# Two-hop graph aggregation plus graph convolution, pre-normalised, over 8192 nodes

A Trainium2 kernel in raw Bass, and a series of changes to it. Each change is traced through the code, then its result is given.

The adjacency is cut into 8 by 8 blocks of 1024 nodes, and the sync engine loads each block as eight 128-row slices into `ring` or, for a diagonal block of the first pass, into `diag`. The tensor engine multiplies these against features that the scalar engine stages from `cat`, and it accumulates in `main` and `odd`. A first pass over all 64 blocks gives the first hop, part of the second hop and the non-zero counts behind `degree`; a pass over 28 blocks finishes the second hop and begins the final layer, and a pass over 36 blocks finishes the final layer. The vector engine normalises, counts and adds the residuals, the gpsimd engine computes the powers of -0.5 and stores the output, and the scalar engine applies tanh and drains PSUM. Each engine runs its own instruction stream, and counting semaphores such as `ktile_read`, `dense_done`, `count_read` and `own_added` order them.

## The reference

~~~python
import numpy as np
import jax
import jax.numpy as jnp
def _softmax(x, axis=-1):
    return jax.nn.softmax(x, axis=axis)
def _gelu(x):
    return jax.nn.gelu(x, approximate=True)
def _silu(x):
    return jax.nn.silu(x)
def _sigmoid(x):
    return jax.nn.sigmoid(x)
def _layernorm(x, axis=-1, eps=1e-05):
    m = jnp.mean(x, axis=axis, keepdims=True)
    v = jnp.var(x, axis=axis, keepdims=True)
    return (x - m) / jnp.sqrt(v + eps)
def _scatter_add(tgt, idx, src, axis=0):
    return tgt.at[idx].add(src)
def _segment_sum(src, seg, n):
    return jax.ops.segment_sum(src, seg, n)
kernel_name = 'mk_adj_preln_d2_adj_r2_426c06'
def setup_inputs(seed: int=0):
    np.random.seed(seed)
    _w = jnp.asarray
    def _rec_inputs():
        import jax
        import jax.numpy as jnp
        _gk = jax.random.key(seed)
        x = -0.000929 + 1 * jax.random.normal(jax.random.fold_in(_gk, 1), (8192, 64), jnp.float32)
        _a = jax.random.bernoulli(jax.random.fold_in(_gk, 2), 0.000244141, (8192, 8192))
        _a = jnp.logical_or(_a, jnp.eye(8192, dtype=bool))
        _af = _a.astype(jnp.float32)
        _af = _af * jax.random.uniform(jax.random.fold_in(_gk, 3), (8192, 8192), jnp.float32, 0.05, 1)
        adj = _af
        return (x, adj)
    x, adj = _rec_inputs()
    def _L0_gnn_setup():
        import jax, jax.numpy as jnp
        import numpy as np
        HOP = 2
        N = 8192
        HIDDEN = 64
        key = jax.random.key(seed)
        k1, k2, k3 = jax.random.split(key, 3)
        user_embs = jax.random.normal(k1, (N, HIDDEN), dtype=jnp.float32)
        adj = jax.random.uniform(k2, (N, N), dtype=jnp.float32)
        limit = float(np.sqrt(6.0 / (2 * HIDDEN + HIDDEN)))
        W = jax.random.uniform(k3, (HOP, 2 * HIDDEN, HIDDEN), dtype=jnp.float32, minval=-limit, maxval=limit)
        return {'user_embs': user_embs, 'adj': adj, 'W': W}
    _L0_gnn_all = _L0_gnn_setup()
    _L0_gnn_in = {k: v for k, v in _L0_gnn_all.items() if k in ('W',)}
    del _L0_gnn_all
    def _L1_gnn_setup():
        import jax, jax.numpy as jnp
        import numpy as np
        N = 8192
        NFEAT = 64
        NHID = 64
        key = jax.random.key(seed)
        k1, k2, k3, k4 = jax.random.split(key, 4)
        x = jax.random.normal(k1, (N, NFEAT), dtype=jnp.float32)
        adj_matrix = jax.random.uniform(k2, (N, N), dtype=jnp.float32)
        degree_norm = jax.random.uniform(k3, (N, 1), dtype=jnp.float32)
        W = jax.random.normal(k4, (NFEAT, NHID), dtype=jnp.float32) / np.sqrt(NFEAT)
        b = jnp.zeros((NHID,), dtype=jnp.float32)
        return {'x': x, 'adj_matrix': adj_matrix, 'degree_norm': degree_norm, 'W': W, 'b': b}
    _L1_gnn_all = _L1_gnn_setup()
    _L1_gnn_in = {k: v for k, v in _L1_gnn_all.items() if k in ('W', 'b')}
    del _L1_gnn_all
    return {'x': x, 'adj': adj, 'L0_gnn_W': _L0_gnn_in['W'], 'L1_gnn_W': _L1_gnn_in['W'], 'L1_gnn_b': _L1_gnn_in['b']}
def reference(x, adj, L0_gnn_W, L1_gnn_W, L1_gnn_b):
    import jax
    import jax.numpy as jnp
    def _L0_gnn_ref(user_embs, adj, W):
        import jax, jax.numpy as jnp
        import numpy as np
        HOP = 2
        N = 8192
        HIDDEN = 64
        x = user_embs
        for k in range(HOP):
            agg = adj @ x
            x = jnp.tanh(jnp.concatenate([agg, x], axis=1) @ W[k])
        return x
    def _L1_gnn_ref(x, adj_matrix, degree_norm, W, b):
        import jax, jax.numpy as jnp
        import numpy as np
        N = 8192
        NFEAT = 64
        NHID = 64
        neighbor_sum = adj_matrix @ x
        sub = x - degree_norm * neighbor_sum
        h = sub @ W + b
        return jax.nn.relu(h)
    deg = jnp.maximum((adj != 0).astype(jnp.float32).sum(-1), 1.0)
    deg = deg ** (-0.5)
    h = jnp.maximum(_layernorm(x, axis=-1), 0.0)
    x = x + _L0_gnn_ref(h, adj, L0_gnn_W)
    h = jnp.maximum(_layernorm(x, axis=-1), 0.0)
    x = x + _L1_gnn_ref(h, adj, deg[..., None], L1_gnn_W, L1_gnn_b)
    return x
_drawn_inputs = setup_inputs
def setup_inputs(seed=0):
    import zlib
    import numpy as np
    out = dict(_drawn_inputs(seed))
    spreads = {'L1_gnn_b': (0.0, 0.1)}
    factors = {}
    for name, (base, spread) in spreads.items():
        noise = np.random.default_rng([zlib.crc32(name.encode()), seed]).standard_normal(out[name].shape)
        drawn = base * np.exp(spread * noise) if base else spread * noise
        out[name] = jnp.asarray(drawn.astype(out[name].dtype))
    for name, factor in factors.items():
        out[name] = (out[name] * factor).astype(out[name].dtype)
    return out
~~~

## The kernel

This version passes the check below.

~~~python
import concourse.bass as bass
from concourse import mybir
from contextlib import ExitStack
F32 = mybir.dt.float32
BF16 = mybir.dt.bfloat16
ALU = mybir.AluOpType
ACT = mybir.ActivationFunctionType
AX = mybir.AxisListType
P = 128
F = 64
BLK = 1024
KT = BLK // P
HALF = 512
EPS = 1e-5
def gnn_program(nc, x_d, adj_d, w0_d, w1_d, w3_d, b_d, out_d):
    NB = x_d.shape[1] // (KT * F)
    GW = KT * F
    COUNTS = 4 * NB + 1
    PASS2 = NB * NB
    PASS3 = PASS2 + NB * (NB - 1) // 2
    def block_at(row, j):
        return NB * row + j
    def block_at2(q, j, skipped=0):
        return PASS2 - skipped + ((q * (q - 1)) >> 1) + j
    def block_at3(t, j, skipped=0):
        before = (t * (2 * NB + 1 - t)) >> 1
        if not isinstance(t, int):
            before = before & (NB * NB - 1)
        return PASS3 - skipped + before + j
    def wrap(i):
        return i & (NB - 1)
    def settled(eng, value):
        return value if isinstance(value, int) else eng.snap(eng.to_reg(value))
    ctx = ExitStack()
    with ctx:
        def sb(name, shape, dt=F32):
            return ctx.enter_context(nc.sbuf_tensor(name, shape, dt))
        def pb(name, shape):
            return ctx.enter_context(nc.psum_tensor(name, shape, F32))
        def sem(name):
            return ctx.enter_context(nc.semaphore(name))
        ring = sb("ring", [P, KT, BLK])
        diag = sb("diag", [P, KT, BLK])
        cat = sb("cat", [P, NB * KT * 2 * F])
        feat = sb("feat", [P, NB * BLK])
        xres = sb("xres", [P, NB * GW])
        stage = [sb(f"stage{h}", [P, 4 * 2 * F]) for h in range(2)]
        act_out = sb("act_out", [P, GW])
        norm_out = sb("norm_out", [P, GW])
        cat_t = sb("cat_t", [P, BLK])
        agg_t = sb("agg_t", [P, BLK])
        centred = sb("centred", [P, GW])
        square = sb("square", [P, GW])
        total = sb("total", [P, KT])
        negmean = sb("negmean", [P, KT])
        sqsum = sb("sqsum", [P, KT])
        var = sb("var", [P, KT])
        rstd = sb("rstd", [P, KT])
        tally = sb("tally", [P, 2 * BLK], BF16)
        tally_out = sb("tally_out", [P, 2 * BLK], BF16)
        degree = sb("degree", [P, NB * KT])
        degree1 = sb("degree1", [P, NB * KT])
        invroot = sb("invroot", [P, NB * KT])
        neg_invroot = sb("neg_invroot", [P, NB * KT])
        minus_half = sb("minus_half", [P, NB * KT])
        w0x = sb("w0x", [P, F])
        w0a = sb("w0a", [F, F])
        w1x = sb("w1x", [P, F])
        w3 = sb("w3", [P, F])
        bias = sb("bias", [P, F])
        ident = sb("ident", [P, P])
        zeros = sb("zeros", [P, HALF], BF16)
        ones = sb("ones", [P, 1], BF16)
        main = pb("main", [P, BLK])
        odd = pb("odd", [P, BLK])
        own = pb("own", [P, BLK])
        dense = pb("dense", [P, HALF])
        turned = pb("turned", [P, HALF])
        ring_full = [sem(f"ring_full{s}") for s in range(KT)]
        diag_full = [sem(f"diag_full{c}") for c in range(KT // 2)]
        x_in = [sem(f"x_in{g}") for g in range(NB)]
        weights_in = sem("weights_in")
        out_stored = sem("out_stored")
        const_made = sem("const_made")
        cat_cleared = sem("cat_cleared")
        ktile_read = sem("ktile_read")
        dense_done = sem("dense_done")
        turned_done = sem("turned_done")
        own_done = sem("own_done")
        counts_done = sem("counts_done")
        staged = sem("staged")
        act_ready = sem("act_ready")
        x1_kept = sem("x1_kept")
        turned_kept = sem("turned_kept")
        drained1 = sem("drained1")
        cat_t_in = sem("cat_t_in")
        drained2 = sem("drained2")
        part_kept = sem("part_kept")
        h2_kept = sem("h2_kept")
        drained3 = sem("drained3")
        h_ready = sem("h_ready")
        norm_step = sem("norm_step")
        counted = sem("counted")
        count_read = sem("count_read")
        own_added = sem("own_added")
        part_cleared = sem("part_cleared")
        agg2_in = sem("agg2_in")
        y_ready = sem("y_ready")
        h2_ready = sem("h2_ready")
        degree_ready = sem("degree_ready")
        agg3_in = sem("agg3_in")
        out_step = sem("out_step")
        rstd_ready = sem("rstd_ready")
        invroot_ready = sem("invroot_ready")
        block = ctx.enter_context(nc.Block())
        def rows_of(buf, lo, hi, r):
            return buf[lo:hi, bass.ds(r * BLK, BLK)]
        def nodes_of(buf, r):
            return buf[:, bass.ds(r * GW, GW)].rearrange("p (k c) -> p k c", c=F)
        def cat_of(r, half):
            v = cat[:, bass.ds(r * KT * 2 * F, KT * 2 * F)].rearrange("p (k c) -> p k c", c=2 * F)
            return v[:, :, half * F:(half + 1) * F]
        def by_tile(buf):
            return buf[:, :].rearrange("p (k c) -> p k c", c=F)
        def spread(small):
            return small.unsqueeze(2).to_broadcast([P, KT, F])
        @block.sync
        def _(sp):
            def load(tile, s):
                sp.dma_start(ring[:, s, :], adj_d[tile]).then_inc(ring_full[s], 16)
            def load_block(row, col, block, steps=None):
                tile0, read0 = settled(sp, (row * NB + col) * KT), settled(sp, KT * block)
                for s in range(KT):
                    tile, read = settled(sp, tile0 + s), settled(sp, read0 + s + 1)
                    if steps is not None:
                        seen = settled(sp, steps + s // 2 + 1)
                        sp.wait_ge(counted, seen)
                    sp.wait_ge(ktile_read, read)
                    load(tile, s)
            def load_diag(row):
                first = row * (NB + 1) * KT
                if not isinstance(row, int):
                    first, free, seen = settled(sp, first), settled(sp, row), settled(sp, COUNTS * row)
                    sp.wait_ge(own_done, free)
                    sp.wait_ge(counted, seen)
                for c in range(KT // 2):
                    src = adj_d[bass.ds(first + 2 * c, 2)]
                    sp.dma_start(diag[:, 2 * c:2 * c + 2, :], src.rearrange("s p r -> p s r")).then_inc(diag_full[c], 16)
            def load_x(g):
                sp.dma_start(xres[:, g * GW:(g + 1) * GW], x_d[:, g * GW:(g + 1) * GW]).then_inc(x_in[g], 16)
            load_x(1)
            load_x(2 % NB)
            for s in range(KT):
                load(KT + s, s)
                if s < NB - 2:
                    load_x((s + 3) % NB)
            for dst, src in ((w0x[0:F, :], w0_d[F:2 * F, :]), (w0x[F:P, :], w0_d[0:F, :]), (w0a[:, :], w0_d[0:F, :]),
                             (w1x[0:F, :], w1_d[F:2 * F, :]), (w1x[F:P, :], w1_d[0:F, :]),
                             (w3[0:F, :], w3_d[:, :]), (w3[F:P, :], w3_d[:, :]),
                             (bias[:, :], b_d.partition_broadcast(P))):
                sp.dma_start(dst, src).then_inc(weights_in, 16)
            def ring_row(row):
                with sp.Fori(1, NB - 1) as j:
                    load_block(row, wrap(row + 1 + j), block_at(row, j) - 1, COUNTS * row + 1 + 4 * (j - 1))
            ring_row(0)
            load_diag(0)
            with sp.Fori(1, NB) as row:
                load_block(row, wrap(row + 1), block_at(row, 0) - 2, COUNTS * row - 8)
                ring_row(row)
                load_diag(row)
            load_block(NB - 2, NB - 1, PASS2 - 2, COUNTS * NB - 8)
            with sp.Fori(2, NB) as q:
                with sp.Fori(0, q) as j:
                    load_block(NB - 1 - q, NB - 1 - j, block_at2(q, j) - 1)
            with sp.Fori(0, NB) as t:
                with sp.Fori(0, NB - t) as j:
                    load_block(NB - 1 - t, wrap(NB - 1 - t - j), block_at3(t, j) - 1)
        @block.tensor
        def _(pe):
            def open_banks(bufs):
                for buf in bufs:
                    for hf in range(2):
                        nc.tensor.matmul(buf[:, hf * HALF:(hf + 1) * HALF], zeros[:, 0:P], zeros[:, :],
                                         start=True, stop=False, skip_group_check=True)
            def stream_block(g, tile_of, full, both):
                for pair in range(KT // 2):
                    st = stage[pair // 2]
                    if pair % 2 == 0:
                        pe.wait_ge(staged, 2 * g + pair // 2 + 1)
                    for s in (2 * pair, 2 * pair + 1):
                        full(s)
                        if both:
                            for hf in range(2):
                                mm = nc.tensor.matmul(main[:, hf * HALF:(hf + 1) * HALF],
                                                      st[:, (s % 4) * P:(s % 4 + 1) * P],
                                                      tile_of(s)[:, hf * HALF:(hf + 1) * HALF],
                                                      start=False, stop=False, skip_group_check=True)
                            mm.then_inc(ktile_read, 1)
                    if not both:
                        for hf in range(2):
                            for s in (2 * pair, 2 * pair + 1):
                                half = s % 2
                                mm = nc.tensor.matmul((main, odd)[half][half * F:(half + 1) * F, hf * HALF:(hf + 1) * HALF],
                                                      st[:, (s % 4) * P:(s % 4) * P + F],
                                                      tile_of(s)[:, hf * HALF:(hf + 1) * HALF],
                                                      start=False, stop=False, skip_group_check=True)
                                if hf == 1:
                                    mm.then_inc(ktile_read, 1)
            def stream_ring(g, n, both):
                stream_block(g, lambda s: ring[:, s, :],
                             lambda s: pe.wait_ge(ring_full[s], 16 * n + 16), both)
            def transposes(tiles):
                for k in range(KT):
                    lo = (k % 2) * F
                    mm = nc.tensor.matmul(turned[lo:lo + F, (k // 2) * P:(k // 2 + 1) * P], tiles(k), ident[:, :],
                                          start=True, stop=True, skip_group_check=True)
                mm.then_inc(turned_done, 1)
            def dense_product(terms, dst):
                for k in range(KT):
                    for i, (lhs, rhs) in enumerate(terms):
                        mm = nc.tensor.matmul(dst[:, k * F:(k + 1) * F], lhs[:, k * P:(k + 1) * P], rhs,
                                              start=(i == 0), stop=(i == len(terms) - 1), skip_group_check=True)
                return mm
            def own_tile(k):
                return act_out[:, k * F:(k + 1) * F]
            def x1_product(row):
                pe.wait_ge(turned_kept, 4 * row + 2)
                pe.wait_ge(count_read, row)
                dense_product([(cat_t[:, :], w0x[:, :]), (agg_t[0:F, :], w0a[:, :])], dense).then_inc(dense_done, 1)
            def own_block(row):
                pe.wait_ge(act_ready, row + 1)
                pe.wait_ge(turned_kept, 4 * row + 2)
                transposes(own_tile)
                pe.wait_ge(own_added, 2 * row)
                for pair in range(KT // 2):
                    for hf in range(2):
                        for half in range(2):
                            k = 2 * pair + half
                            mm = nc.tensor.matmul(own[half * F:(half + 1) * F, hf * HALF:(hf + 1) * HALF], own_tile(k),
                                                  diag[:, k, hf * HALF:(hf + 1) * HALF],
                                                  start=(pair == 0), stop=(pair == KT // 2 - 1), skip_group_check=True)
                mm.then_inc(own_done, 1)
                pe.wait_ge(counted, COUNTS * row + COUNTS)
                for k in range(KT):
                    for half in range(2):
                        lo = half * BLK + k * P
                        mm = nc.tensor.matmul(dense[:, k:k + 1], tally_out[:, lo:lo + P], ones[:, :],
                                              start=(half == 0), stop=(half == 1), skip_group_check=True)
                mm.then_inc(counts_done, 1)
            def diagonal(row):
                stream_block(block_at(row, NB - 1), lambda s: diag[:, s, :],
                             lambda s: pe.wait_ge(diag_full[s // 2], 16 * row + 16), False)
                pe.wait_ge(turned_kept, 4 * row)
                transposes(lambda k: stage[k // 4][:, (k % 4) * P:(k % 4) * P + F])
            def right_blocks(row):
                with pe.Fori(0, NB - 1 - row) as j:
                    stream_ring(block_at(row, j), (NB - 1) * row + j, False)
            pe.wait_ge(const_made, 4)
            open_banks((main, odd))
            right_blocks(0)
            diagonal(0)
            pe.wait_ge(weights_in, 8 * 16)
            with pe.Fori(1, NB) as row:
                pe.wait_ge(drained1, 3 * row)
                open_banks((main, odd))
                x1_product(row - 1)
                with pe.If(row < NB - 1):
                    right_blocks(row)
                own_block(row - 1)
                with pe.Fori(0, row) as col:
                    stream_ring((NB - 1) * row + NB - 1 + col, (NB - 2) * row + NB - 1 + col, True)
                diagonal(row)
            pe.wait_ge(drained1, 3 * NB)
            open_banks((main,))
            x1_product(NB - 1)
            own_block(NB - 1)
            def x2_product(q):
                pe.wait_ge(cat_t_in, q)
                pe.wait_ge(agg2_in, q)
                dense_product([(cat_t[:, :], w1x[:, :])], dense).then_inc(dense_done, 1)
            def h2_transposes(q):
                pe.wait_ge(h2_ready, q)
                pe.wait_ge(turned_kept, 4 * NB + 2 * (q - 1))
                transposes(lambda k: norm_out[:, k * F:(k + 1) * F])
            pe.wait_ge(count_read, NB)
            x2_product(1)
            h2_transposes(1)
            stream_ring(PASS2, PASS2 - NB, True)
            with pe.Fori(2, NB) as q:
                pe.wait_ge(drained2, q - 1)
                pe.wait_ge(agg2_in, q)
                open_banks((main,))
                x2_product(q)
                with pe.Fori(0, q - 1) as j:
                    stream_ring(block_at2(q, j), block_at2(q, j, NB), True)
                h2_transposes(q)
                stream_ring(block_at2(q, q - 1), block_at2(q, q - 1, NB), True)
            def out_product(t):
                pe.wait_ge(cat_t_in, NB + 1 + t)
                pe.wait_ge(drained3, t + 1)
                pe.wait_ge(agg3_in, t + 1)
                pe.wait_ge(out_step, 4 * t)
                dense_product([(cat_t[0:F, :], w3[0:F, :])], dense)
                dense_product([(agg_t[:, :], w3[:, :])], turned).then_inc(dense_done, 1)
            pe.wait_ge(drained2, NB - 1)
            pe.wait_ge(agg2_in, NB)
            open_banks((main, odd))
            x2_product(NB)
            with pe.Fori(0, NB) as j:
                stream_ring(block_at3(0, j), block_at3(0, j, NB), False)
            h2_transposes(NB)
            pe.wait_ge(turned_kept, 6 * NB)
            with pe.Fori(1, NB) as t:
                pe.wait_ge(drained3, t)
                pe.wait_ge(agg3_in, t)
                open_banks((main, odd))
                out_product(t - 1)
                with pe.Fori(0, NB - t) as j:
                    stream_ring(block_at3(t, j), block_at3(t, j, NB), False)
            out_product(NB - 1)
        @block.scalar
        def _(act):
            def stage_block(g, col, free=True, width=2 * F):
                src = cat[:, bass.ds(col * KT * 2 * F, KT * 2 * F)].rearrange("p (k c) -> p k c", c=2 * F)
                for h in range(2):
                    if free:
                        act.wait_ge(ktile_read, KT * (g - 1) + 4 * (h + 1))
                    dst = stage[h][:, :].rearrange("p (k c) -> p k c", c=2 * F)
                    nc.scalar.copy(dst[:, :, 0:width], src[:, 4 * h:4 * h + 4, 0:width]).then_inc(staged, 1)
            def tanh_rows(done):
                act.wait_ge(dense_done, done)
                nc.scalar.activation(act_out[:, :], dense[:, :], ACT.Tanh).then_inc(act_ready, 1)
            def keep_x1(row):
                act.wait_ge(act_ready, row + 1)
                nc.scalar.copy(cat_of(row, 1), by_tile(act_out)).then_inc(x1_kept, 1)
            def keep_turned(count, dst):
                act.wait_ge(turned_done, count)
                tiles = dst.rearrange("p (m two c) -> p two m c", two=2, c=P)
                for half in range(2):
                    src = turned[half * F:(half + 1) * F, :].rearrange("p (m c) -> p m c", c=P)
                    nc.scalar.copy(tiles[:, half], src).then_inc(turned_kept, 1)
            def drain_row(row):
                act.wait_ge(ktile_read, KT * NB * row + KT * NB)
                nc.scalar.copy(agg_t[0:F, :], main[0:F, :]).then_inc(drained1, 1)
                nc.scalar.copy(cat_t[F:P, :], odd[F:P, :]).then_inc(drained1, 1)
                nc.scalar.copy(rows_of(feat, F, P, row), main[F:P, :]).then_inc(drained1, 1)
            act.wait_ge(cat_cleared, 1)
            act.wait_ge(h_ready, 1)
            stage_block(0, 1, free=False)
            with act.Fori(1, NB - 1) as j:
                act.wait_ge(h_ready, j + 1)
                stage_block(block_at(0, j), j + 1)
            act.wait_ge(h_ready, NB)
            stage_block(block_at(0, NB - 1), 0)
            keep_turned(1, cat_t[0:F, :])
            drain_row(0)
            with act.Fori(1, NB) as row:
                act.wait_ge(turned_done, 2 * row - 1)
                stage_block(block_at(row, 0), wrap(row + 1))
                act.wait_ge(own_done, row - 1)
                tanh_rows(row)
                keep_x1(row - 1)
                act.wait_ge(x1_kept, row)
                with act.Fori(1, NB - 1) as j:
                    stage_block(block_at(row, j), wrap(row + 1 + j))
                stage_block(block_at(row, NB - 1), row)
                keep_turned(2 * row, rows_of(feat, 0, F, row - 1))
                keep_turned(2 * row + 1, cat_t[0:F, :])
                drain_row(row)
            act.wait_ge(own_done, NB - 1)
            tanh_rows(NB)
            keep_x1(NB - 1)
            keep_turned(2 * NB, rows_of(feat, 0, F, NB - 1))
            def bring_features(value, row):
                act.wait_ge(dense_done, value)
                nc.scalar.copy(cat_t[0:F, :], rows_of(feat, 0, F, row)).then_inc(cat_t_in, 1)
            def keep_part(q):
                act.wait_ge(drained2, q - 1)
                act.wait_ge(agg2_in, q)
                nc.scalar.copy(rows_of(feat, F, P, NB - q), agg_t[F:P, :]).then_inc(part_kept, 1)
            def keep_h2(q):
                act.wait_ge(h2_ready, q)
                nc.scalar.copy(cat_of(NB - q, 0), by_tile(norm_out)).then_inc(h2_kept, 1)
                act.wait_ge(h2_kept, q)
            act.wait_ge(turned_kept, 4 * NB)
            act.wait_ge(x1_kept, NB)
            bring_features(NB, NB - 1)
            act.wait_ge(own_done, NB)
            tanh_rows(NB + 1)
            keep_h2(1)
            act.wait_ge(turned_done, 2 * NB - 1)
            stage_block(PASS2, NB - 1)
            keep_turned(2 * NB + 1, rows_of(feat, 0, F, NB - 1))
            bring_features(NB + 1, NB - 2)
            def drain_partial(q):
                act.wait_ge(ktile_read, KT * block_at2(q + 1, 0))
                nc.scalar.copy(agg_t[F:P, :], main[0:F, :]).then_inc(drained2, 1)
            drain_partial(1)
            with act.Fori(2, NB) as q:
                stage_block(block_at2(q, 0), NB - 1)
                act.wait_ge(y_ready, q - 1)
                tanh_rows(NB + q)
                keep_part(q)
                with act.If(q > 2):
                    with act.Fori(1, q - 1) as j:
                        stage_block(block_at2(q, j), NB - 1 - j)
                keep_h2(q)
                stage_block(block_at2(q, q - 1), wrap(NB - q))
                keep_turned(2 * NB + q, rows_of(feat, 0, F, NB - q))
                bring_features(NB + q, NB - 1 - q)
                act.wait_ge(part_kept, q - 1)
                drain_partial(q)
            def drain_even(t):
                act.wait_ge(ktile_read, KT * block_at3(t + 1, 0))
                nc.scalar.copy(agg_t[0:F, :], main[0:F, :]).then_inc(drained3, 1)
            stage_block(block_at3(0, 0), NB - 1, width=F)
            act.wait_ge(y_ready, NB - 1)
            tanh_rows(2 * NB)
            keep_part(NB)
            with act.Fori(1, NB - 1) as j:
                stage_block(block_at3(0, j), NB - 1 - j, width=F)
            keep_h2(NB)
            stage_block(block_at3(0, NB - 1), 0, width=F)
            keep_turned(3 * NB, rows_of(feat, 0, F, 0))
            bring_features(2 * NB, NB - 1)
            drain_even(0)
            act.wait_ge(turned_kept, 6 * NB)
            with act.Fori(1, NB) as t:
                with act.Fori(0, NB - t) as j:
                    stage_block(block_at3(t, j), wrap(NB - 1 - t - j), width=F)
                bring_features(2 * NB + t, NB - 1 - t)
                drain_even(t)
        @block.vector
        def _(dve):
            def norm_first(i, src):
                def after(k):
                    dve.wait_ge(norm_step, 6 * i + k)
                nc.vector.tensor_reduce(total[:, :], src, AX.X, ALU.add).then_inc(norm_step, 1)
                after(1)
                nc.vector.tensor_scalar(negmean[:, :], total[:, :], -1.0 / F, None, ALU.mult).then_inc(norm_step, 1)
                after(2)
                nc.vector.tensor_tensor(by_tile(centred), src, spread(negmean[:, :]), ALU.add).then_inc(norm_step, 1)
                after(3)
                nc.vector.tensor_tensor(by_tile(square), by_tile(centred), by_tile(centred), ALU.mult).then_inc(norm_step, 1)
                after(4)
                nc.vector.tensor_reduce(sqsum[:, :], by_tile(square), AX.X, ALU.add).then_inc(norm_step, 1)
                after(5)
                nc.vector.tensor_scalar(var[:, :], sqsum[:, :], 1.0 / F, EPS, ALU.mult, ALU.add).then_inc(norm_step, 1)
            def norm_last(i, dst):
                dve.wait_ge(rstd_ready, i + 1)
                return nc.vector.scalar_tensor_tensor(out=dst, in0=by_tile(centred), scalar=0.0,
                                                      in1=spread(rstd[:, :]), op0=ALU.max, op1=ALU.mult)
            def count(done, dst, tiles):
                dve.wait_ge(counted, done)
                nc.vector.scalar_tensor_tensor(out=dst[:, :], in0=tiles.rearrange("p s r -> p (s r)"), scalar=0.0,
                                               in1=tally[:, :], op0=ALU.not_equal, op1=ALU.add).then_inc(counted, 1)
            def count_ring(row, j):
                for c in range(KT // 2):
                    for s in (2 * c, 2 * c + 1):
                        dve.wait_ge(ring_full[s], 16 * ((NB - 1) * row + j) + 16)
                    count(COUNTS * row + 1 + 4 * j + c, tally, ring[:, 2 * c:2 * c + 2, :])
            def count_diag(row):
                for c in range(KT // 2):
                    dve.wait_ge(diag_full[c], 16 * row + 16)
                    dst = tally if c < KT // 2 - 1 else tally_out
                    count(COUNTS * row + 1 + 4 * (NB - 1) + c, dst, diag[:, 2 * c:2 * c + 2, :])
            def take_counts(row):
                dve.wait_ge(counts_done, row + 1)
                nc.vector.tensor_copy(degree[:, bass.ds(row * KT, KT)], dense[:, 0:KT]).then_inc(count_read, 1)
            def add_own(row):
                dve.wait_ge(own_done, row + 1)
                dve.wait_ge(drained1, 3 * row + 3)
                part = rows_of(feat, F, P, row)
                nc.vector.tensor_tensor(part, part, own[F:P, :], ALU.add).then_inc(own_added, 1)
                dve.wait_ge(own_added, 2 * row + 1)
                nc.vector.tensor_tensor(part, part, own[0:F, :], ALU.add).then_inc(own_added, 1)
            def x_first(i, g):
                dve.wait_ge(x_in[g], 16)
                norm_first(i, nodes_of(xres, g))
            nc.vector.memset(cat[:, :].rearrange("p (k c) -> p k c", c=2 * F)[:, :, F:2 * F], 0.0).then_inc(cat_cleared, 1)
            x_first(0, 1)
            nc.vector.memset(tally[:, :], 0.0).then_inc(counted, 1)
            norm_last(0, cat_of(1, 0)).then_inc(h_ready, 1)
            for j in range(NB - 1):
                x_first(j + 1, (j + 2) % NB)
                count_ring(0, j)
                norm_last(j + 1, cat_of((j + 2) % NB, 0)).then_inc(h_ready, 1)
            count_diag(0)
            with dve.Fori(1, NB) as row:
                dve.wait_ge(counted, COUNTS * row)
                nc.vector.memset(tally[:, :], 0.0).then_inc(counted, 1)
                with dve.Fori(0, NB - 1) as j:
                    count_ring(row, j)
                dve.wait_ge(counts_done, row)
                count_diag(row)
                take_counts(row - 1)
                add_own(row - 1)
            take_counts(NB - 1)
            add_own(NB - 1)
            def y_and_norm(q, row):
                y = nodes_of(xres, row)
                dve.wait_ge(act_ready, NB + q)
                nc.vector.tensor_tensor(y, y, by_tile(act_out), ALU.add).then_inc(y_ready, 1)
                dve.wait_ge(y_ready, q)
                norm_first(NB + q - 1, nodes_of(xres, wrap(row)))
            def h2_rows(q):
                norm_last(NB + q - 1, by_tile(norm_out)).then_inc(h2_ready, 1)
            dve.wait_ge(own_added, 2 * NB)
            dve.wait_ge(dense_done, NB)
            nc.vector.tensor_copy(cat_t[F:P, :], rows_of(feat, F, P, NB - 1)).then_inc(agg2_in, 1)
            dve.wait_ge(agg2_in, 1)
            nc.vector.memset(rows_of(feat, F, P, NB - 1), 0.0).then_inc(part_cleared, 1)
            y_and_norm(1, NB - 1)
            h2_rows(1)
            dve.wait_ge(count_read, NB)
            nc.vector.tensor_scalar(degree1[:, :], degree[:, :], 1.0, None, ALU.max).then_inc(degree_ready, 1)
            with dve.Fori(2, NB + 1) as q:
                row = settled(dve, NB - q)
                dve.wait_ge(ktile_read, KT * block_at2(q, 0))
                dve.wait_ge(dense_done, NB + q - 1)
                nc.vector.tensor_tensor(cat_t[F:P, :], rows_of(feat, F, P, row), main[F:P, :],
                                        ALU.add).then_inc(agg2_in, 1)
                y_and_norm(q, row)
                dve.wait_ge(h2_kept, q - 1)
                dve.wait_ge(turned_done, 2 * NB + q - 1)
                h2_rows(q)
            dve.wait_ge(invroot_ready, 1)
            nc.vector.tensor_scalar(neg_invroot[:, :], invroot[:, :], -1.0, None, ALU.mult).then_inc(degree_ready, 1)
            dve.wait_ge(part_cleared, 1)
            dve.wait_ge(degree_ready, 2)
            with dve.Fori(0, NB) as t:
                row = settled(dve, NB - 1 - t)
                dve.wait_ge(ktile_read, KT * block_at3(t + 1, 0))
                dve.wait_ge(part_kept, NB - 1)
                dve.wait_ge(dense_done, 2 * NB + t)
                nc.vector.tensor_tensor(agg_t[F:P, :], rows_of(feat, F, P, row), odd[F:P, :],
                                        ALU.add).then_inc(agg3_in, 1)
                dve.wait_ge(dense_done, 2 * NB + 1 + t)
                scale = neg_invroot[:, bass.ds(row * KT, KT)].unsqueeze(2).to_broadcast([P, KT, F])
                nc.vector.tensor_tensor(by_tile(square), by_tile(turned), scale, ALU.mult).then_inc(out_step, 1)
                dve.wait_ge(out_step, 4 * t + 1)
                nc.vector.tensor_tensor(centred[:, :], square[:, :], dense[:, :], ALU.add).then_inc(out_step, 1)
                dve.wait_ge(out_step, 4 * t + 2)
                nc.vector.tensor_tensor(by_tile(square), by_tile(centred),
                                        bias[:, :].unsqueeze(1).to_broadcast([P, KT, F]), ALU.add).then_inc(out_step, 1)
                dve.wait_ge(out_step, 4 * t + 3)
                y = nodes_of(xres, row)
                nc.vector.scalar_tensor_tensor(out=y, in0=by_tile(square), scalar=0.0, in1=y,
                                               op0=ALU.max, op1=ALU.add).then_inc(out_step, 1)
        @block.gpsimd
        def _(pool):
            nc.gpsimd.memset(ident[:, :], 0.0).then_inc(const_made, 1)
            nc.gpsimd.memset(zeros[:, :], 0.0).then_inc(const_made, 1)
            nc.gpsimd.memset(ones[:, :], 1.0).then_inc(const_made, 1)
            pool.wait_ge(const_made, 3)
            nc.gpsimd.affine_select(out=ident[:, :], in_=ident[:, :], compare_op=ALU.not_equal, fill=1.0, base=0,
                                    pattern=[[-1, P]], channel_multiplier=1).then_inc(const_made, 1)
            nc.gpsimd.memset(minus_half[:, :], -0.5).then_inc(const_made, 1)
            pool.wait_ge(const_made, 5)
            def power(i):
                pool.wait_ge(norm_step, 6 * i + 6)
                nc.gpsimd.tensor_tensor(rstd[:, :], var[:, :], minus_half[:, 0:KT], ALU.pow).then_inc(rstd_ready, 1)
            with pool.Fori(0, NB + 1) as i:
                power(i)
            pool.wait_ge(degree_ready, 1)
            nc.gpsimd.tensor_tensor(invroot[:, :], degree1[:, :], minus_half[:, :], ALU.pow).then_inc(invroot_ready, 1)
            with pool.Fori(NB + 1, 2 * NB) as i:
                power(i)
            with pool.Fori(0, NB) as t:
                first = settled(pool, (NB - 1 - t) * GW)
                pool.wait_ge(out_step, 4 * t + 4)
                rows = bass.ds(first, GW)
                pool.dma_start(out_d[:, rows], xres[:, rows]).then_inc(out_stored, 16)
            pool.wait_ge(out_stored, 16 * NB)
def kernel(**inputs):
    import numpy as np
    import concourse.bacc as bacc
    from concourse.bass_utils import run_bass_kernel_spmd
    n, f = inputs["x"].shape
    nb = n // BLK
    def node_major(a):
        return np.ascontiguousarray(a.reshape(n // P, P, f).transpose(1, 0, 2).reshape(P, -1))
    adj = np.asarray(inputs["adj"]).reshape(nb, BLK, nb, KT, P)
    arrays = {
        "x": node_major(np.asarray(inputs["x"])),
        "adj": np.ascontiguousarray(adj.transpose(0, 2, 3, 4, 1)).reshape(nb * nb * KT, P, BLK),
        "w0": np.ascontiguousarray(inputs["L0_gnn_W"][0]),
        "w1": np.ascontiguousarray(inputs["L0_gnn_W"][1]),
        "w3": np.ascontiguousarray(inputs["L1_gnn_W"]),
        "b": np.ascontiguousarray(inputs["L1_gnn_b"]),
    }
    nc = bacc.Bacc("TRN2", target_bir_lowering=False, num_devices=1)
    args = [nc.dram_tensor("in_" + name, a.shape, mybir.dt.from_np(a.dtype), kind="ExternalInput").ap()
            for name, a in arrays.items()]
    out = nc.dram_tensor("out", (P, n // P * f), F32, kind="ExternalOutput").ap()
    gnn_program(nc, *args, out)
    r = run_bass_kernel_spmd(nc, [{"in_" + name: a for name, a in arrays.items()}], core_ids=[0])
    return r.results[0]["out"].reshape(P, n // P, f).transpose(1, 0, 2).reshape(n, f)
~~~

## The check

Each version is built for the chip and then run in the instruction-level simulator with its race detector on. The run must end, and the outputs must be finite and agree with the reference within bounds. A version can fail by a data race (a PSUM bank conflict among them), a semaphore race, a deadlock, NaN or inf, wrong values, a read of memory that it has not written, or a refusal by the build. The simulator fills memory that was never written with NaN and refuses most reads of bytes that still belong to an earlier tile.

## Change 1, to the kernel above

~~~diff
--- before.py
+++ after.py
@@ -512,7 +512,7 @@
             nc.vector.memset(rows_of(feat, F, P, NB - 1), 0.0).then_inc(part_cleared, 1)
             y_and_norm(1, NB - 1)
             h2_rows(1)
-            dve.wait_ge(count_read, NB)
+            dve.wait_ge(count_read, NB + 1)
             nc.vector.tensor_scalar(degree1[:, :], degree[:, :], 1.0, None, ALU.max).then_inc(degree_ready, 1)
             with dve.Fori(2, NB + 1) as q:
                 row = settled(dve, NB - q)
~~~

The change raises by one the value of `count_read` that the vector engine waits for before it computes `degree1` from `degree`. Two things are to be checked: whether the increments that `take_counts` gives `count_read` can bring it to `NB + 1`, and whether every `degree` column is written before the `tensor_scalar` into `degree1` reads it.

`count_read` is raised only by the `tensor_copy` in `take_counts`, once per call. The vector engine calls `take_counts(row - 1)` in `dve.Fori(1, NB)`, 7 trips with `NB` = 8, and then `take_counts(NB - 1)`. These 8 increments all stand before the changed line on the same engine, and none follows. `dve.wait_ge(count_read, NB + 1)` asks for 9, so the vector engine stops there.

Each copy writes 8 columns, so at 8 all 64 columns of `degree` are written. The data is complete, but the `tensor_scalar` into `degree1` never starts.

The other engines then close up. `degree_ready` stays 0, which holds `pool.wait_ge(degree_ready, 1)`. The tensor engine finishes the block at `PASS2` and at `q` = 2 waits for `agg2_in` 2, which the vector loop behind the stuck wait would give. The scalar engine waits in `tanh_rows(NB + q)` for `dense_done` 10 from `x2_product(2)`. The sync engine waits for `ktile_read` 521, while 65 streamed blocks have made 520. The kernel deadlocks.

Verdict: it deadlocks.

Result: the version deadlocked.

~~~text
DeadlockException: Deadlock detected!
simulate(): machine quiescent with 12 timeline(s) still parked — deadlock:
  The program has branches, so an instruction said to be still to come may never run.
  Core 0: DVE is stuck at I-2737 (TensorScalarPtr, kernel.py:516): count_read (Sem142) is 8 and must be >= 9. Everything found on this core that adds to it has run; DVE I-2709 (TensorCopy, kernel.py:469) is the last in program order.
  Core 0: PL is stuck at I-2961 (TensorTensor, kernel.py:566): degree_ready (Sem148) is 0 and must be >= 1. DVE I-2737 (TensorScalarPtr, kernel.py:516) would add 1, but DVE is stuck at it; 1 more instruction would add to it.
[cut]
~~~

## Change 2, to the kernel above

~~~diff
--- before.py
+++ after.py
@@ -225,13 +225,13 @@
                 return act_out[:, k * F:(k + 1) * F]
             def x1_product(row):
                 pe.wait_ge(turned_kept, 4 * row + 2)
-                pe.wait_ge(count_read, row)
+                pe.wait_ge(count_read, row + 1)
                 dense_product([(cat_t[:, :], w0x[:, :]), (agg_t[0:F, :], w0a[:, :])], dense).then_inc(dense_done, 1)
             def own_block(row):
                 pe.wait_ge(act_ready, row + 1)
                 pe.wait_ge(turned_kept, 4 * row + 2)
                 transposes(own_tile)
-                pe.wait_ge(own_added, 2 * row)
+                pe.wait_ge(own_added, 2 * row + 2)
                 for pair in range(KT // 2):
                     for hf in range(2):
                         for half in range(2):
@@ -282,7 +282,7 @@
                 pe.wait_ge(h2_ready, q)
                 pe.wait_ge(turned_kept, 4 * NB + 2 * (q - 1))
                 transposes(lambda k: norm_out[:, k * F:(k + 1) * F])
-            pe.wait_ge(count_read, NB)
+            pe.wait_ge(count_read, NB + 1)
             x2_product(1)
             h2_transposes(1)
             stream_ring(PASS2, PASS2 - NB, True)
@@ -299,7 +299,7 @@
                 pe.wait_ge(cat_t_in, NB + 1 + t)
                 pe.wait_ge(drained3, t + 1)
                 pe.wait_ge(agg3_in, t + 1)
-                pe.wait_ge(out_step, 4 * t)
+                pe.wait_ge(out_step, 4 * t + 4)
                 dense_product([(cat_t[0:F, :], w3[0:F, :])], dense)
                 dense_product([(agg_t[:, :], w3[:, :])], turned).then_inc(dense_done, 1)
             pe.wait_ge(drained2, NB - 1)
@@ -357,7 +357,6 @@
             with act.Fori(1, NB) as row:
                 act.wait_ge(turned_done, 2 * row - 1)
                 stage_block(block_at(row, 0), wrap(row + 1))
-                act.wait_ge(own_done, row - 1)
                 tanh_rows(row)
                 keep_x1(row - 1)
                 act.wait_ge(x1_kept, row)
@@ -367,7 +366,6 @@
                 keep_turned(2 * row, rows_of(feat, 0, F, row - 1))
                 keep_turned(2 * row + 1, cat_t[0:F, :])
                 drain_row(row)
-            act.wait_ge(own_done, NB - 1)
             tanh_rows(NB)
             keep_x1(NB - 1)
             keep_turned(2 * NB, rows_of(feat, 0, F, NB - 1))
@@ -472,8 +470,11 @@
                 dve.wait_ge(drained1, 3 * row + 3)
                 part = rows_of(feat, F, P, row)
                 nc.vector.tensor_tensor(part, part, own[F:P, :], ALU.add).then_inc(own_added, 1)
-                dve.wait_ge(own_added, 2 * row + 1)
+                dve.wait_ge(own_added, 2 * row + 3)
                 nc.vector.tensor_tensor(part, part, own[0:F, :], ALU.add).then_inc(own_added, 1)
+            dve.sem_inc(count_read, 1)
+            dve.sem_inc(own_added, 2)
+            dve.sem_inc(out_step, 4)
             def x_first(i, g):
                 dve.wait_ge(x_in[g], 16)
                 norm_first(i, nodes_of(xres, g))
@@ -505,14 +506,14 @@
                 norm_first(NB + q - 1, nodes_of(xres, wrap(row)))
             def h2_rows(q):
                 norm_last(NB + q - 1, by_tile(norm_out)).then_inc(h2_ready, 1)
-            dve.wait_ge(own_added, 2 * NB)
+            dve.wait_ge(own_added, 2 * NB + 2)
             dve.wait_ge(dense_done, NB)
             nc.vector.tensor_copy(cat_t[F:P, :], rows_of(feat, F, P, NB - 1)).then_inc(agg2_in, 1)
             dve.wait_ge(agg2_in, 1)
             nc.vector.memset(rows_of(feat, F, P, NB - 1), 0.0).then_inc(part_cleared, 1)
             y_and_norm(1, NB - 1)
             h2_rows(1)
-            dve.wait_ge(count_read, NB)
+            dve.wait_ge(count_read, NB + 1)
             nc.vector.tensor_scalar(degree1[:, :], degree[:, :], 1.0, None, ALU.max).then_inc(degree_ready, 1)
             with dve.Fori(2, NB + 1) as q:
                 row = settled(dve, NB - q)
@@ -538,12 +539,12 @@
                 dve.wait_ge(dense_done, 2 * NB + 1 + t)
                 scale = neg_invroot[:, bass.ds(row * KT, KT)].unsqueeze(2).to_broadcast([P, KT, F])
                 nc.vector.tensor_tensor(by_tile(square), by_tile(turned), scale, ALU.mult).then_inc(out_step, 1)
-                dve.wait_ge(out_step, 4 * t + 1)
+                dve.wait_ge(out_step, 4 * t + 5)
                 nc.vector.tensor_tensor(centred[:, :], square[:, :], dense[:, :], ALU.add).then_inc(out_step, 1)
-                dve.wait_ge(out_step, 4 * t + 2)
+                dve.wait_ge(out_step, 4 * t + 6)
                 nc.vector.tensor_tensor(by_tile(square), by_tile(centred),
                                         bias[:, :].unsqueeze(1).to_broadcast([P, KT, F]), ALU.add).then_inc(out_step, 1)
-                dve.wait_ge(out_step, 4 * t + 3)
+                dve.wait_ge(out_step, 4 * t + 7)
                 y = nodes_of(xres, row)
                 nc.vector.scalar_tensor_tensor(out=y, in0=by_tile(square), scalar=0.0, in1=y,
                                                op0=ALU.max, op1=ALU.add).then_inc(out_step, 1)
@@ -568,7 +569,7 @@
                 power(i)
             with pool.Fori(0, NB) as t:
                 first = settled(pool, (NB - 1 - t) * GW)
-                pool.wait_ge(out_step, 4 * t + 4)
+                pool.wait_ge(out_step, 4 * t + 8)
                 rows = bass.ds(first, GW)
                 pool.dma_start(out_d[:, rows], xres[:, rows]).then_inc(out_stored, 16)
             pool.wait_ge(out_stored, 16 * NB)
~~~

The change has the vector engine add starting amounts to `count_read`, `own_added` and `out_step`, raises their waits to match, and drops two of the scalar engine's three `own_done` waits. Two things are to be checked: whether `own_block` has finished reading `act_out` before a later `tanh_rows` overwrites it, and whether every wait on the three semaphores still demands the same completed work.

`tanh_rows(row)` overwrites `act_out` after `dense_done` reaches `row`. That increment sits on the last matmul of `x1_product(row - 1)`, issued in trip `row`; `own_block(row - 2)` was issued in trip `row - 1`. The Trainium skill, page "TensorE: Matmul & The Clock Gate", states that matmuls start and complete in program order, so the transposes and `own` matmuls have read `act_out` by then. `tanh_rows(NB)` waits for 8, given by `x1_product(NB - 1)` after the loop, behind `own_block(NB - 2)`. `act.wait_ge(own_done, NB)` still guards `tanh_rows(NB + 1)`.

The three `sem_inc` calls add 1, 2 and 4 once, ahead of the vector engine's first `memset` and behind no wait. `count_read` has three waits, each raised by 1; `own_added` has three, each raised by 2; `out_step` has five, each raised by 4. The constant stands on both sides, so each wait demands the same completed work. The totals are 8 + 1 = 9, 16 + 2 = 18 and 32 + 4 = 36, which equal the largest waits, so every wait can also be met.

Verdict: it passes the check.

Result: the version passed the check.

## Change 3, to the kernel above

~~~diff
--- before.py
+++ after.py
@@ -533,10 +533,10 @@
                 dve.wait_ge(ktile_read, KT * block_at3(t + 1, 0))
                 dve.wait_ge(part_kept, NB - 1)
                 dve.wait_ge(dense_done, 2 * NB + t)
-                nc.vector.tensor_tensor(agg_t[F:P, :], rows_of(feat, F, P, row), odd[F:P, :],
+                nc.vector.tensor_tensor(agg_t[F:P, :], rows_of(feat, F, P, NB - 1 - t), odd[F:P, :],
                                         ALU.add).then_inc(agg3_in, 1)
                 dve.wait_ge(dense_done, 2 * NB + 1 + t)
-                scale = neg_invroot[:, bass.ds(row * KT, KT)].unsqueeze(2).to_broadcast([P, KT, F])
+                scale = neg_invroot[:, bass.ds((NB - 1 - t) * KT, KT)].unsqueeze(2).to_broadcast([P, KT, F])
                 nc.vector.tensor_tensor(by_tile(square), by_tile(turned), scale, ALU.mult).then_inc(out_step, 1)
                 dve.wait_ge(out_step, 4 * t + 1)
                 nc.vector.tensor_tensor(centred[:, :], square[:, :], dense[:, :], ALU.add).then_inc(out_step, 1)
@@ -544,7 +544,7 @@
                 nc.vector.tensor_tensor(by_tile(square), by_tile(centred),
                                         bias[:, :].unsqueeze(1).to_broadcast([P, KT, F]), ALU.add).then_inc(out_step, 1)
                 dve.wait_ge(out_step, 4 * t + 3)
-                y = nodes_of(xres, row)
+                y = nodes_of(xres, NB - 1 - t)
                 nc.vector.scalar_tensor_tensor(out=y, in0=by_tile(square), scalar=0.0, in1=y,
                                                op0=ALU.max, op1=ALU.add).then_inc(out_step, 1)
         @block.gpsimd
@@ -567,9 +567,8 @@
             with pool.Fori(NB + 1, 2 * NB) as i:
                 power(i)
             with pool.Fori(0, NB) as t:
-                first = settled(pool, (NB - 1 - t) * GW)
                 pool.wait_ge(out_step, 4 * t + 4)
-                rows = bass.ds(first, GW)
+                rows = bass.ds((NB - 1 - t) * GW, GW)
                 pool.dma_start(out_d[:, rows], xres[:, rows]).then_inc(out_stored, 16)
             pool.wait_ge(out_stored, 16 * NB)
 def kernel(**inputs):
~~~

The change replaces the snapped `row` and `first` with `NB - 1 - t` written out in the vector engine's output loop and the gpsimd store loop. Two things are to be checked: whether each unsnapped index into `feat`, `neg_invroot` and `xres` builds and selects block `NB - 1 - t` on every pass, and whether the store's `rows` names the same block in `out_d` and `xres`.

`t` runs from 0 to 7 on both engines, and no line in either body rewrites it, so `NB - 1 - t` is 7 down to 0 at every use in a pass. The starts are `(NB - 1 - t) * BLK` from 7168 to 0 in `feat`, 8192 wide; `(NB - 1 - t) * KT` from 56 to 0 in `neg_invroot`, 64 wide; and `(NB - 1 - t) * GW` from 3584 to 0 in `xres`, 4096 wide. Each slice fits and is the one that `row` named. The form already builds unsnapped: `take_counts` slices with `bass.ds(row * KT, KT)` from a vector loop counter, and `bring_features(2 * NB + t, NB - 1 - t)` does so with this very expression.

In the store loop `rows` is one slice object, used in both `out_d[:, rows]` and `xres[:, rows]`, each 4096 columns wide. `pool.wait_ge(out_step, 4 * t + 4)` still precedes the DMA. That count is the fourth increment of pass `t`, carried by the `scalar_tensor_tensor` that writes `y` in block `NB - 1 - t`. The store therefore moves the finished block.

Verdict: it passes the check.

Result: the version passed the check.

## Change 4, to the kernel above

~~~diff
--- before.py
+++ after.py
@@ -126,32 +126,18 @@
             return small.unsqueeze(2).to_broadcast([P, KT, F])
         @block.sync
         def _(sp):
-            def load(tile, s):
-                sp.dma_start(ring[:, s, :], adj_d[tile]).then_inc(ring_full[s], 16)
-            def load_block(row, col, block, steps=None):
-                tile0, read0 = settled(sp, (row * NB + col) * KT), settled(sp, KT * block)
-                for s in range(KT):
-                    tile, read = settled(sp, tile0 + s), settled(sp, read0 + s + 1)
-                    if steps is not None:
-                        seen = settled(sp, steps + s // 2 + 1)
-                        sp.wait_ge(counted, seen)
-                    sp.wait_ge(ktile_read, read)
-                    load(tile, s)
+            def load(n, row, col, s):
+                sp.dma_start(ring[:, s, :], adj_d[(row * NB + col) * KT + s]).then_inc(ring_full[s], 16)
             def load_diag(row):
-                first = row * (NB + 1) * KT
-                if not isinstance(row, int):
-                    first, free, seen = settled(sp, first), settled(sp, row), settled(sp, COUNTS * row)
-                    sp.wait_ge(own_done, free)
-                    sp.wait_ge(counted, seen)
                 for c in range(KT // 2):
-                    src = adj_d[bass.ds(first + 2 * c, 2)]
+                    src = adj_d[bass.ds((row * NB + row) * KT + 2 * c, 2)]
                     sp.dma_start(diag[:, 2 * c:2 * c + 2, :], src.rearrange("s p r -> p s r")).then_inc(diag_full[c], 16)
             def load_x(g):
                 sp.dma_start(xres[:, g * GW:(g + 1) * GW], x_d[:, g * GW:(g + 1) * GW]).then_inc(x_in[g], 16)
             load_x(1)
             load_x(2 % NB)
             for s in range(KT):
-                load(KT + s, s)
+                load(0, 0, 1, s)
                 if s < NB - 2:
                     load_x((s + 3) % NB)
             for dst, src in ((w0x[0:F, :], w0_d[F:2 * F, :]), (w0x[F:P, :], w0_d[0:F, :]), (w0a[:, :], w0_d[0:F, :]),
@@ -159,22 +145,37 @@
                              (w3[0:F, :], w3_d[:, :]), (w3[F:P, :], w3_d[:, :]),
                              (bias[:, :], b_d.partition_broadcast(P))):
                 sp.dma_start(dst, src).then_inc(weights_in, 16)
-            def ring_row(row):
-                with sp.Fori(1, NB - 1) as j:
-                    load_block(row, wrap(row + 1 + j), block_at(row, j) - 1, COUNTS * row + 1 + 4 * (j - 1))
-            ring_row(0)
+            def ring_row(row, first):
+                with sp.Fori(first, NB - 1) as j:
+                    for s in range(KT):
+                        sp.wait_ge(ktile_read, KT * (block_at(row, j) - 1) + s + 1)
+                        sp.wait_ge(counted, COUNTS * row + 2 + 4 * (j - 1) + s // 2)
+                        load(None, row, wrap(row + 1 + j), s)
+            ring_row(0, 1)
             load_diag(0)
             with sp.Fori(1, NB) as row:
-                load_block(row, wrap(row + 1), block_at(row, 0) - 2, COUNTS * row - 8)
-                ring_row(row)
+                for s in range(KT):
+                    sp.wait_ge(ktile_read, KT * (block_at(row, 0) - 2) + s + 1)
+                    sp.wait_ge(counted, COUNTS * row - 7 + s // 2)
+                    load(None, row, wrap(row + 1), s)
+                ring_row(row, 1)
+                sp.wait_ge(own_done, row)
+                sp.wait_ge(counted, COUNTS * row)
                 load_diag(row)
-            load_block(NB - 2, NB - 1, PASS2 - 2, COUNTS * NB - 8)
+            for s in range(KT):
+                sp.wait_ge(ktile_read, KT * (PASS2 - 2) + s + 1)
+                sp.wait_ge(counted, COUNTS * NB - 7 + s // 2)
+                load(None, NB - 2, NB - 1, s)
             with sp.Fori(2, NB) as q:
                 with sp.Fori(0, q) as j:
-                    load_block(NB - 1 - q, NB - 1 - j, block_at2(q, j) - 1)
+                    for s in range(KT):
+                        sp.wait_ge(ktile_read, KT * (block_at2(q, j) - 1) + s + 1)
+                        load(None, NB - 1 - q, NB - 1 - j, s)
             with sp.Fori(0, NB) as t:
                 with sp.Fori(0, NB - t) as j:
-                    load_block(NB - 1 - t, wrap(NB - 1 - t - j), block_at3(t, j) - 1)
+                    for s in range(KT):
+                        sp.wait_ge(ktile_read, KT * (block_at3(t, j) - 1) + s + 1)
+                        load(None, NB - 1 - t, wrap(NB - 1 - t - j), s)
         @block.tensor
         def _(pe):
             def open_banks(bufs):
~~~

The change drops `load_block` and its snapped values from the sync engine, and writes the tile indices and wait values as expressions inside the loops. Two things are to be checked: whether the unsnapped `adj_d` indices and wait values fit the sync engine's registers in the nested loops, and whether the inlined `ktile_read` and `counted` values hold each load until its `ring` slot has been read.

The sync loops nest at most two deep, so only counters such as `t` and `j` must survive from one unrolled load to the next; each index or wait value is consumed by its own `dma_start` or `wait_ge`. The removed `load_block` kept `tile0` and `read0` across eight loads and snapped `tile`, `read` and `seen` besides. The scalar engine already waits on the unsnapped `KT * (g - 1) + 4 * (h + 1)` with `g` from `block_at3(t, j)`, two loops deep. The smallest waits are 1 on `ktile_read` and 2 on `counted`, so none is negative.

Slice `s` of block `b` is read when `ktile_read` is `KT * b + s + 1`. For `j` ≥ 1 the slot's occupant is `block_at(row, j) - 1`; a row's first load follows a block held in `diag`, so its occupant is `block_at(row, 0) - 2`. The count over slice `s` of block `j - 1` is number `COUNTS * row + 2 + 4 * (j - 1) + s // 2`. For the previous row's last ring block it is 33(`row` - 1) + 26 + `s // 2`, which is `COUNTS * row - 7 + s // 2`. Passes two and three do no counting, so `ktile_read` alone holds each slot that one of their blocks occupies.

Verdict: it passes the check.

Result: the version passed the check.

## Change 5, on top of change 2

~~~diff
--- before.py
+++ after.py
@@ -513,7 +513,7 @@
             nc.vector.memset(rows_of(feat, F, P, NB - 1), 0.0).then_inc(part_cleared, 1)
             y_and_norm(1, NB - 1)
             h2_rows(1)
-            dve.wait_ge(count_read, NB + 1)
+            dve.wait_ge(count_read, NB)
             nc.vector.tensor_scalar(degree1[:, :], degree[:, :], 1.0, None, ALU.max).then_inc(degree_ready, 1)
             with dve.Fori(2, NB + 1) as q:
                 row = settled(dve, NB - q)
~~~

The change lowers from `NB + 1` to `NB` the value of `count_read` that the vector engine waits for before it computes `degree1`. Two things are to be checked: whether the `degree` write in `take_counts(NB - 1)` is ordered before the `tensor_scalar` that reads `degree`, and whether `degree_ready` reaches the gpsimd `pow` only once `degree1` holds every block's counts.

`dve.sem_inc(count_read, 1)` gives one count at the start, so the lowered wait for 8 is met by `take_counts(0)` to `take_counts(6)` and does not itself cover the copy of `take_counts(NB - 1)`. The tensor engine still has `pe.wait_ge(count_read, NB + 1)`, which is 9 and needs all eight copies complete. Only then does `x2_product(1)` run and raise `dense_done` to 9. `tanh_rows(NB + 1)` waits for that 9 and raises `act_ready` to 9. On the vector engine `y_and_norm(1, NB - 1)` waits for `act_ready` 9 and stands before the `tensor_scalar` into `degree1`. The last write of `degree` thus precedes the read through `count_read`, `dense_done` and `act_ready`.

`degree_ready` has two increments. The first is on the `tensor_scalar` itself, over all 64 columns. The second is on the `neg_invroot` product, which waits for `invroot_ready`, and that comes from the gpsimd `pow`. So `pool.wait_ge(degree_ready, 1)` can be met only by the completed `degree1`, made from eight blocks' counts.

Verdict: it passes the check.

Result: the version passed the check.

## Change 6, on top of change 2

~~~diff
--- before.py
+++ after.py
@@ -282,7 +282,7 @@
                 pe.wait_ge(h2_ready, q)
                 pe.wait_ge(turned_kept, 4 * NB + 2 * (q - 1))
                 transposes(lambda k: norm_out[:, k * F:(k + 1) * F])
-            pe.wait_ge(count_read, NB + 1)
+            pe.wait_ge(count_read, NB)
             x2_product(1)
             h2_transposes(1)
             stream_ring(PASS2, PASS2 - NB, True)
~~~

The change lowers from `NB + 1` to `NB` the value of `count_read` that the tensor engine waits for before `x2_product(1)`. Two things are to be checked: whether `take_counts(NB - 1)` has finished reading `dense` before `x2_product(1)` writes it, and whether the `agg2_in` increment that `x2_product(1)` awaits comes after that read on the vector engine.

With one count from `dve.sem_inc(count_read, 1)`, the lowered wait for 8 is met after `take_counts(6)`, so it no longer covers the read of `dense[:, 0:KT]` in `take_counts(7)`. `x2_product(1)` writes `dense` only after two more waits, `pe.wait_ge(cat_t_in, q)` and `pe.wait_ge(agg2_in, q)` with `q` = 1. The second must carry the order.

`agg2_in` first rises on the `tensor_copy` into `cat_t[F:P, :]`, behind `dve.wait_ge(own_added, 2 * NB + 2)`, which is 18. Seven rows and the starting 2 make 16, so 17 and 18 are the two adds of `add_own(7)`, which follows `take_counts(7)`.

The first add reads `own[F:P, :]`, starting in quadrant 2, while the previous PSUM read, `dense[:, 0:KT]`, started in quadrant 0. By the Trainium skill, page "VectorE: DVE Perf Modes", such an instruction is held until every earlier Vector instruction has finished. The read of `dense` is therefore complete before `own_added` 17, hence before 18, `agg2_in` 1 and the matmuls of `x2_product(1)`.

Verdict: it passes the check.

Result: the version passed the check.
